# A change to a kernel

A Trainium2 kernel in raw Bass. Each change is traced through the code before it is run; then its result is given, and at the end why.

## The inputs

From the reference program:

~~~python
kernel_name = 'mk_macaron_d1_jaxref_r4_59a0f5'
~~~

The reference program's inputs, by name, type and shape:

~~~text
L0_attn_x: float32 [8, 1024, 256]
L0_attn_W: float32 [256, 256]
L0_attn_k_norm_w: float32 [16]
L0_attn_o_norm_w: float32 [256]
L0_attn_o_norm_b: float32 [256]
L0_attn_eta_raw: float32 [16]
L0_attn_lam_logit: float32 [16]
L0_ffn_wf: float32 [256, 256]
L0_ffn_uf: float32 [256, 256]
L0_ffn_bf: float32 [256]
L0_ffn_wi: float32 [256, 256]
L0_ffn_ui: float32 [256, 256]
L0_ffn_bi: float32 [256]
L0_ffn_wc: float32 [256, 256]
L0_ffn_uc: float32 [256, 256]
L0_ffn_bc: float32 [256]
L0_ffn_wo: float32 [256, 256]
L0_ffn_uo: float32 [256, 256]
L0_ffn_bo: float32 [256]
L0_ffn_in_c: float32 [256]
~~~

## The kernel

This version passes the check below. Parts that the changes do not touch are left out, as marked.

~~~python
from contextlib import ExitStack
import concourse.bass as bass
from concourse import mybir
F32 = mybir.dt.float32
I32 = mybir.dt.int32
ALU = mybir.AluOpType
ACT = mybir.ActivationFunctionType
AX = mybir.AxisListType
P = 128
B, L, D, H = 8, 1024, 256, 16
HD = D // H
KT = D // P
NB = L // P
C = 8
SUB = C // 2
CH = P // C
VH = HD // 2
LN_EPS = 1e-5
RMS_EPS = 1.1920928955078125e-07
MAGIC = float(0x5F3759DF)
EF_W = P * 2 * HD
KG_W = P * HD
ROW = EF_W + KG_W + P
WF, WI, WC, WO, WS, UF, UI, UC, UO = range(9)
class Link:
    def __init__(self, eng, sem, base):
        self.eng, self.sem, self.at = eng, sem, base
    def __call__(self, ins):
        ins.then_inc(self.sem, 1)
        self.at = self.at + 1
        return self.at
    def wait(self):
        self.eng.wait_ge(self.sem, self.at)
    def wait_pos(self):
        wait_pos(self.eng, self.sem, self.at)
RSQRT_OPS = 11
LN_OPS = RSQRT_OPS + 1
def rsqrt(eng, link, y, x, a, src, eps, scale, ops):
    for k in ops:
        if k == 0:
# ... lines 41 to 52 left out
class LayerNorm:
    def __init__(self, stats, unread, name, sem):
# ... lines 55 to 58 left out
        self.found, self.applied = sem(f"{name}_found"), sem(f"{name}_applied")
    def sums(self, act, n, src, tiles):
        def mean(b):
            act.activation(self.unread[:, b % 2, :], src[:, b, :], ACT.Copy, scale=-1.0 / D,
                           accum_out=self.neg_mean[:, b:b + 1]).then_inc(self.summed, 1)
        def distance(b):
            act.wait_ge(self.summed, 8 * n + b + 1)
            wait_pos(act, self.spread, 8 * n + b - 1)
            act.activation(self.unread[:, 2 + b % 2, :], src[:, b, :], ACT.Square, bias=self.neg_mean[:, b:b + 1],
                           accum_out=self.total[:, b:b + 1]).then_inc(self.spread, 1)
        if tiles[0] == 0:
            wait_pos(act, self.found, LN_OPS * n)
        wait_pos(act, self.summed, 8 * n + tiles[0])
        for b in tiles:
            mean(b)
            if b > tiles[0]:
                distance(b - 1)
        distance(tiles[-1])
    def coefficients(self, dve, n, ops=range(LN_OPS)):
        link = Link(dve, self.found, n * LN_OPS + ops[0])
        if ops[0] == 0:
            dve.wait_ge(self.spread, 8 * (n + 1))
            wait_pos(dve, self.applied, 8 * n)
        link.wait_pos()
        rsqrt(dve, link, self.rs, self.x, self.a, self.total, LN_EPS, 1.0 / D, [k for k in ops if k < RSQRT_OPS])
        if ops[-1] == RSQRT_OPS:
            link.wait()
            link(dve.tensor_tensor(self.nm, self.neg_mean, self.rs, ALU.mult))
    def coefficients_bn(self, dve, n, src, stats):
# ... lines 88 to 98 left out
        link(dve.scalar_tensor_tensor(out=self.nm, in0=stats[:, :, 6], scalar=-1.0, in1=self.rs,
                                      op0=ALU.mult, op1=ALU.mult))
    def apply(self, act, n, dst, src, tiles):
        act.wait_ge(self.found, (n + 1) * LN_OPS)
        for b in tiles:
            act.activation(dst[:, b, :], src[:, b, :], ACT.Identity, bias=self.nm[:, b:b + 1],
                           scale=self.rs[:, b:b + 1]).then_inc(self.applied, 1)
class Block:
# ... lines 107 to 109 left out
        self.real = not self.fixed or 0 <= self.n < NB
        self.landed = 16 * (u + 1) if self.fixed else 16 * u + 16
    def ahead(self, d):
        q = (self.p + d) % 2
        return Block(self.u + (self.p + d - q) // 2, q)
    @property
    def reuses(self):
        return not self.fixed or self.n >= 2
def wait_pos(eng, sem, value):
    if not isinstance(value, int) or value > 0:
        eng.wait_ge(sem, value)
def build(nc, x, weights, cols, rows, lanes, out):
    ctx = ExitStack()
    with ctx:
        def sb(name, shape):
            return ctx.enter_context(nc.sbuf_tensor(name, shape, F32))[:]
        def sem(name):
            return ctx.enter_context(nc.semaphore(name))
        x1_d = nc.dram_tensor("x1_scratch", (NB, P, B, D), F32).ap()
        efk_d = nc.dram_tensor("efk_scratch", (NB, P, ROW), F32).ap()
# ... lines 130 to 144 left out
        def rows_of(k):
            return io[:, k * B * D:(k + 1) * B * D].rearrange("p (b d) -> p b d", b=B)
        xn, xt = rows_of(0), [rows_of(3), rows_of(4)]
# ... lines 148 to 161 left out
        sums = prod_v[:, 0:CH * 2 * HD].rearrange("p (n w) -> p n w", w=2 * HD)
        def part(n, w=B * D):
            return area[:, n * B * D:n * B * D + w]
# ... lines 165 to 168 left out
        def alpha_of(buf):
            return buf[:, EF_W + KG_W:ROW]
        def diagonal(v, m):
            return v[:, :, m * C:m * C + (C - m - 1) * (C + 1) + 1:C + 1]
        ps = [ctx.enter_context(nc.psum_tensor(f"ps{k}", [P, 512], F32))[:] for k in range(8)]
# ... lines 174 to 177 left out
        GATES = [(w, u, j * D + m * P, m) for w, u, j in ((WF, UF, 0), (WI, UI, 1)) for m in range(KT)]
        CAND = [(WC, UC, m * P, m) for m in range(KT)]
        XMM = [(0, w, col, m, k) for w, _, col, m in GATES for k in range(KT)] + \
              [(1, w, col, m, k) for w, _, col, m in CAND for k in range(KT)]
        CMM = [(0, u, col, m, k) for _, u, col, m in GATES for k in range(KT)] + \
              [(1, u, col, m, k) for _, u, col, m in CAND for k in range(KT)]
        NX, FI = len(XMM), len(GATES) * KT
        class Ffn:
            def __init__(self, tag, tr_b, ct_b, h_b, freed):
# ... lines 187 to 193 left out
                self.h_read, self.h_act, self.x_done = sem(f"{tag}_h_read"), sem(f"{tag}_h_act"), sem(f"{tag}_x_done")
            def pe_front(self, pe, b, fills):
                for j in fills:
                    k, r = j // 2, j % 2
                    pe.wait_ge(self.ln.applied, 8 * b.n + 4 * r + 4)
                    if self.h_b[2] is self.tr_b[0]:
                        wait_pos(pe, self.h_read, 5 * (b.n - 1))
                    wait_pos(pe, self.xnT_done, 4 * b.n + j + 1 - len(self.tr_b))
                    for e in range(4):
                        mm = pe.transpose(self.tr_b[j % len(self.tr_b)][:, e * P:(e + 1) * P],
                                          xn[:, 4 * r + e, k * P:(k + 1) * P], ident)
                    mm.then_inc(self.tr_full, 1)
            def act_front(self, act, b, fills):
                for j in fills:
                    k, r = j // 2, j % 2
                    if j == 0 and b.reuses:
                        act.wait_ge(self.h_full, 4 * (b.n - 1))
                    act.wait_ge(self.tr_full, 4 * b.n + j + 1)
                    act.copy(xnT[b.p][:, k, 4 * r:4 * r + 4, :],
                             self.tr_b[j % len(self.tr_b)].rearrange("p (r c) -> p r c", r=4)).then_inc(self.xnT_done, 1)
            def act_apply(self, act, b, tiles):
                if tiles[0] == 0:
                    wait_pos(act, self.tr_full, 4 * b.n)
                self.ln.apply(act, b.n, xn, xt[b.p], tiles)
            def pe_step(self, pe, b, t, lo=0, hi=2 * NX):
                q = t % 2
                banks = (fi_b[q], g_b[q])
                full = (self.fi_full, self.g_full)
                for x in range(lo, hi):
                    if t == 0 and x >= NX:
                        break
                    g, w, col, m, k = (XMM + CMM)[x]
                    if x == 0:
                        if t == 0:
                            pe.wait_ge(self.xnT_done, 4 * (b.n + 1))
                        if t < 2:
                            wait_pos(pe, self.h_read, 5 * (b.n - 1) + self.freed[t])
                        else:
                            pe.wait_ge(self.fi_read, 8 * b.n + t - 1)
                    if x == FI and t > 0:
                        wait_pos(pe, self.g_read, 8 * b.n + t - 1)
                    if x == NX:
                        pe.wait_ge(self.c_done, 8 * b.n + t)
                    rhs = xnT[b.p][:, k, t, :] if x < NX else cst[:, k * P:(k + 1) * P]
                    mm = pe.matmul(banks[g][:, col:col + P], wt[:, w, k, m * P:(m + 1) * P], rhs,
                                   start=(x in (0, FI)), stop=(k == KT - 1 and (t == 0 or x >= NX)),
                                   skip_group_check=True)
                    last = x + (NX if t == 0 else 0)
                    if last in (NX + FI - 1, 2 * NX - 1):
                        mm.then_inc(full[g], 1)
            def act_step(self, act, b, t, parts=(0, 1)):
                q = t % 2
                bias = bias0 if t == 0 else colv
                if 0 in parts:
                    self.act_fi(act, b, t, q, bias)
                if 1 in parts:
                    act.wait_ge(self.g_full, 8 * b.n + t + 1)
                    for m in range(KT):
                        a = act.activation(gates[q][:, 2, m * P:(m + 1) * P], g_b[q][:, m * P:(m + 1) * P], ACT.Tanh,
                                           bias=bias[:, 2, m:m + 1])
                    a.then_inc(self.g_read, 1)
# ... lines 255 to 263 left out
            def dve_step(self, dve, b, t):
                q = t % 2
                dve.wait_ge(self.fi_read, 8 * b.n + t + 1)
                if t == 0:
                    for m in range(KT):
                        a = dve.tensor_scalar(fc[:, m * P:(m + 1) * P], gates[q][:, 0, m * P:(m + 1) * P],
                                              colv[:, 3, m:m + 1], None, ALU.mult)
                else:
                    dve.wait_ge(self.c_done, 8 * b.n + t)
                    a = dve.tensor_tensor(fc, gates[q][:, 0, :], cst, ALU.mult)
                a.then_inc(self.products, 1)
                dve.wait_ge(self.g_read, 8 * b.n + t + 1)
                dve.tensor_tensor(ig, gates[q][:, 1, :], gates[q][:, 2, :], ALU.mult).then_inc(self.products, 1)
                dve.wait_ge(self.products, 2 * (8 * b.n + t + 1))
                dve.tensor_tensor(cst, fc, ig, ALU.add).then_inc(self.c_done, 1)
            def pe_cterm(self, pe, b):
                pe.wait_ge(self.c_done, 8 * b.n + 8)
                for k in range(KT):
                    mm = pe.matmul(self.ct_b[:, 0:D], cst[:, k * P:(k + 1) * P], wt[:, UO, k, :],
                                   start=(k == 0), stop=(k == KT - 1))
                mm.then_inc(self.ct_full, 1)
            def pe_h(self, pe, b, j, e):
                if e == 0:
                    if j == 0:
                        pe.wait_ge(self.fi_read, 8 * b.n + 8)
                    if j == 2:
                        if self.h_b[2] is self.tr_b[0]:
                            pe.wait_ge(self.xnT_done, 4 * (b.n + (2 if b.ahead(1).real else 1)))
                        else:
                            pe.wait_ge(self.g_read, 8 * b.n + 8)
                for k in range(KT):
                    mm = pe.matmul(self.h_b[j][:, e * D:(e + 1) * D], xnT[b.p][:, k, 2 * j + e, :], wt[:, WO, k, :],
                                   start=(e == 0 and k == 0), stop=(k == KT - 1), skip_group_check=True)
                if e == 1:
                    mm.then_inc(self.h_full, 1)
            def dve_cterm(self, dve, b):
                dve.wait_ge(self.ct_full, b.n + 1)
                dve.tensor_tensor(cterm, self.ct_b[:, 0:D], rowv[:, 0, :], ALU.add).then_inc(self.h_read, 1)
            def dve_h(self, dve, b, j):
                dve.wait_ge(self.h_full, 4 * b.n + j + 1)
                dve.wait_ge(self.h_read, 5 * b.n + 1)
                wait_pos(dve, self.x_done, 4 * b.n + j - 1)
                dve.tensor_tensor(hs[j % 2], self.h_b[j].rearrange("p (e d) -> p e d", e=2),
                                  cterm.unsqueeze(1).to_broadcast([P, 2, D]), ALU.add).then_inc(self.h_read, 1)
            def act_h(self, act, b, j):
                act.wait_ge(self.h_read, 5 * b.n + j + 2)
                act.activation(hs[j % 2], hs[j % 2], ACT.Tanh).then_inc(self.h_act, 1)
            def dve_x(self, dve, b, j):
                dve.wait_ge(self.h_act, 4 * b.n + j + 1)
                v = xt[b.p][:, 2 * j:2 * j + 2, :]
                dve.scalar_tensor_tensor(out=v, in0=hs[j % 2], scalar=0.5, in1=v,
                                         op0=ALU.mult, op1=ALU.add).then_inc(self.x_done, 1)
# ... lines 316 to 328 left out
        MS_OPS = 1 + RSQRT_OPS
        PR = 16
        ALPHA, DOTS, INNER = 2, C, 2 * (SUB - 1)
        ROWS = 2 * SUB
        SOLVE = ALPHA + DOTS + INNER + ROWS + INNER
        FILLS = C - 1 + SUB
        def by_head(v):
            return v.rearrange("p (g d) -> p g d", d=HD)
# ... lines 337 to 352 left out
        def prep_pool(pool, b, slot):
            n = b.n
            if slot == 1:
                pool.wait_ge(ln2.applied, 8 * (n + 1))
                pool.tensor_tensor(xt[b.p], xt[b.p], rowv[:, 2:3, :].to_broadcast([P, B, D]), ALU.add).then_inc(xb_done, 1)
            elif slot == 3:
                pool.wait_ge(pr_full, PR * n + 4)
# ... lines 360 to 435 left out
        def solve_act(act, b, piece):
            n, p = b.n, b.p
            k4 = kl[p].rearrange("p (n i) d -> p n i d", i=C)
            if piece == "square":
                act.wait_ge(pr_read, PR * (n + 1))
                act.activation(efk[p][:, EF_W:EF_W + KG_W], part(4 + p), ACT.Square).then_inc(squared, 1)
            elif piece[0] == "ef":
                i = piece[1]
                act.activation(ef_of(efk[p])[:, :, i, 0:HD], k4[:, :, i, :], ACT.Copy,
                               scale=lam_p[:, i:i + 1]).then_inc(scaled, 1)
            elif piece[0] == "kg":
                i = piece[1]
                if i == 0:
                    act.wait_ge(solved, SOLVE * n + DOTS + 1)
                act.activation(kg_of(efk[p]).rearrange("p (n i) d -> p n i d", i=C)[:, :, i, :], k4[:, :, i, :],
                               ACT.Copy, scale=gk[:, i:i + 1]).then_inc(scaled, 1)
        def fill(n, g):
            v = prod_g[:, g % 2, :]
            if g < C - 1:
                v = v[:, 0:CH * (C - 1 - g) * HD].rearrange("p (n i d) -> p n i d", i=C - 1 - g, d=HD)
            else:
                v = v.rearrange("p (n j w) -> p n j w", j=SUB, w=2 * HD)
            return v, FILLS * n + g + 1
        def drained(n, g):
            return SOLVE * n + (g + 1 if g < C - 1 else DOTS + ALPHA + INNER + 2 * (g - C + 1) + 1)
        def solve_pool(pool, b, fills):
            n, p = b.n, b.p
            k4 = kl[p].rearrange("p (n i) d -> p n i d", i=C)
            for g in fills:
                if g == 0:
                    pool.wait_ge(pr_read, PR * (n + 1))
                if g < 2:
                    wait_pos(pool, solved, drained(n - 1, FILLS - 2 + (FILLS + g) % 2))
                elif g == C - 1:
                    pool.wait_ge(solved, SOLVE * n + ALPHA + DOTS + INNER)
                else:
                    pool.wait_ge(solved, drained(n, g - 2))
                v, _ = fill(n, g)
                if g < C - 1:
                    m = g + 1
                    pool.tensor_tensor(v, k4[:, :, m:C, :], k4[:, :, 0:C - m, :], ALU.mult).then_inc(prods_g, 1)
                else:
                    i = SUB + g - (C - 1)
                    pool.tensor_tensor(v, ef_of(efk[p])[:, :, 0:SUB, :],
                                       dots[:, :, i, 0:SUB].unsqueeze(3).to_broadcast([P, CH, SUB, 2 * HD]),
                                       ALU.mult).then_inc(prods_g, 1)
        def solve_dve(dve, b, piece):
# ... lines 483 to 485 left out
            if piece == "alpha":
# ... lines 487 to 490 left out
                link(dve.tensor_scalar(alpha_of(efk[p]), alpha_of(efk[p]), gl[:, 0:1], 1.0, ALU.mult, ALU.add))
            elif piece[0] == "dots":
                m = piece[1]
                v, there = fill(n, m - 1)
                dve.wait_ge(prods_g, there)
                dve.tensor_reduce(diagonal(dots.rearrange("p n i j -> p n (i j)"), m), v, AX.X, ALU.add).then_inc(solved, 1)
            elif piece == "scale":
                dve.wait_ge(solved, base + C - 1)
                dve.tensor_tensor(dots, dots, glt[:].unsqueeze(1).to_broadcast([P, CH, C, C]), ALU.mult).then_inc(solved, 1)
            elif piece[0] == "inner":
                _, half, j = piece
                link = Link(dve, solved, base + ALPHA + DOTS + half * (INNER + ROWS) + 2 * j)
                rows_i, at = SUB - 1 - j, SUB * half + j
                if (half, j) == (0, 0):
                    dve.wait_ge(scaled, 2 * C * n + C)
                link.wait()
                prod = prod_v[:, 0:rows_i * CH * 2 * HD].rearrange("p (n i w) -> p n i w", i=rows_i, w=2 * HD)
                link(dve.tensor_tensor(prod, ef[:, :, at:at + 1, :].to_broadcast([P, CH, rows_i, 2 * HD]),
                                       dots[:, :, at + 1:at + 1 + rows_i, at:at + 1].to_broadcast([P, CH, rows_i, 2 * HD]),
                                       ALU.mult))
                link.wait()
                v = ef[:, :, at + 1:at + 1 + rows_i, :]
                link(dve.tensor_tensor(v, v, prod, ALU.add))
            elif piece[0] == "row":
                i = piece[1]
                g = C - 1 + i - SUB
# ... lines 517 to 519 left out
                dve.wait_ge(prods_g, there)
                link(dve.tensor_reduce(sums, v.rearrange("p n j w -> p n w j"), AX.X, ALU.add))
                link.wait()
                link(dve.tensor_tensor(ef[:, :, i, :], ef[:, :, i, :], sums, ALU.add))
        e0_in = sem("p2_e0_in")
        LAST = Block(NB // 2 - 1, 1)
        POOL_FILLS = {0: (0, 1), 1: (2,), 2: (3, 4), 3: (5, 6), 6: (7, 8), 7: (9, 10)}
        ACT_PIECES = {0: ["square"] + [("ef", i) for i in range(C)], 6: [("kg", i) for i in range(C)]}
        DVE_PIECES = {1: [(3, ("inner", 1, 1)), (3, ("inner", 1, 2)), (2, ("dots", 1))],
# ... lines 529 to 534 left out
                      8: [(2, ("row", SUB + 3)), (2, ("inner", 1, 0))]}
        def blocks(count):
            return [Block(i // 2, i % 2) for i in range(count)]
        def first_sp(sp):
            for b in blocks(NB + 1):
                solved_b, freed = b.ahead(-2), b.ahead(-1)
                if not b.real:
                    sp.wait_ge(x_out[0], 16 * (NB // 2))
                    sp.wait_ge(e_out[0], 16)
                    sp.wait_ge(ff.h_full, 4 * NB)
                    sp.dma_start(lane_buf(Block(0, 0)), efk_d[0]).then_inc(e0_in, 16)
                if freed.real:
                    sp.wait_ge(xb_done, freed.n + 1)
                    sp.dma_start(x1_d[freed.n], xt[freed.p]).then_inc(x_out[freed.p], 16)
                    if freed.ahead(2).real:
                        sp.wait_ge(x_out[freed.p], freed.landed)
                        sp.dma_start(xt[freed.p], x_v[freed.n + 2]).then_inc(x_in[freed.p], 16)
                if solved_b.real and b.real:
                    store_lanes(sp, solved_b)
        def store_lanes(sp, b):
# ... lines 555 to 557 left out
        def first_dve(dve):
            for b in blocks(NB):
                for t in range(9):
                    if t < 8 and b.real:
                        ff.dve_step(dve, b, t)
                    if t == 0 and b.ahead(-1).real:
                        for j in (2, 3):
                            ff.dve_h(dve, b.ahead(-1), j)
                        for j in (2, 3):
                            ff.dve_x(dve, b.ahead(-1), j)
                    if b.ahead(-1).real:
                        prep_dve(dve, b.ahead(-1), t)
                    if b.real and b.ahead(1).real and t == 6:
                        ff.ln.coefficients(dve, b.n + 1)
                    if t == 8:
                        ff.dve_cterm(dve, b)
                        for j in (0, 1):
                            ff.dve_h(dve, b, j)
                        for j in (0, 1):
                            ff.dve_x(dve, b, j)
                    for behind, piece in DVE_PIECES.get(t, ()):
                        if b.ahead(-behind).real:
                            solve_dve(dve, b.ahead(-behind), piece)
            for j in (2, 3):
                ff.dve_h(dve, LAST, j)
            for j in (2, 3):
                ff.dve_x(dve, LAST, j)
            prep_dve(dve, LAST, 0)
            for j in (1, 2):
# ... lines 587 to 592 left out
        def first_pool(pool):
            for b in blocks(NB):
                for t in range(8):
                    if b.ahead(-1).real:
                        prep_pool(pool, b.ahead(-1), t)
                    if b.ahead(-2).real:
                        solve_pool(pool, b.ahead(-2), POOL_FILLS.get(t, ()))
            solve_pool(pool, LAST.ahead(-1), (0, 1))
            prep_pool(pool, LAST, 1)
            prep_pool(pool, LAST, 3)
            solve_pool(pool, LAST.ahead(-1), (2,))
            prep_pool(pool, LAST, 5)
            solve_pool(pool, LAST.ahead(-1), range(3, C - 1))
        def first_pe(pe):
            for b in blocks(NB + 1):
                for t in range(8):
                    if b.real:
                        ff.pe_step(pe, b, t)
                    if t == 0 and b.ahead(-1).real:
                        for j in (2, 3):
                            for e in range(2):
                                ff.pe_h(pe, b.ahead(-1), j, e)
                    if b.ahead(-1).real:
                        prep_pe(pe, b.ahead(-1), t)
                if b.real:
                    for e in range(2):
                        ff.pe_h(pe, b, 0, e)
                    ff.pe_cterm(pe, b)
                    for e in range(2):
                        ff.pe_h(pe, b, 1, e)
                    if b.ahead(1).real:
                        ff.pe_front(pe, b.ahead(1), range(4))
        def act_norm(act, b, tiles):
            if tiles[0] == 0:
                act.wait_ge(x_in[b.p], b.landed)
            ff.ln.sums(act, b.n, xt[b.p], tiles)
        def first_act(act):
            for b in blocks(NB + 1):
                for t in range(8):
                    if b.real:
                        ff.act_step(act, b, t)
                    if t == 0 and b.ahead(-1).real:
                        for j in (2, 3):
                            ff.act_h(act, b.ahead(-1), j)
                    if b.ahead(-1).real:
                        prep_act(act, b.ahead(-1), t)
                    if b.ahead(-2).real:
                        for piece in ACT_PIECES.get(t, ()) if b.real or t == 0 else ():
                            solve_act(act, b.ahead(-2), piece)
                    if b.real and b.ahead(1).real:
                        if t in (4, 5):
                            act_norm(act, b.ahead(1), range(4 * (t - 4), 4 * (t - 4) + 4))
                        if t == 7:
                            ff.act_apply(act, b.ahead(1), range(8))
                if b.real:
                    if b.ahead(1).real:
                        ff.act_front(act, b.ahead(1), range(4))
                    for j in (0, 1):
                        ff.act_h(act, b, j)
        st_b, py_b = ps[4:6], ps[7]
        fg = Ffn("f2", [ps[6]], py_b, [fi_b[0], fi_b[1], g_b[0], g_b[1]], (4, 5))
        e_in, x1_in, o_out = by_turns("p2_e_in"), by_turns("p2_x1_in"), by_turns("p2_out")
        def lane_buf(b):
            return io[:, 0:ROW] if b.fixed and b.n == 0 else efk[1 - b.p]
        def lanes_in(b):
            if b.fixed and b.n == 0:
                return e0_in, 16
            return e_in[1 - b.p], b.ahead(-1).landed
        ln3 = LayerNorm(stats_buf[1], prod_g[:, 0, 0:4 * D].rearrange("p (k d) -> p k d", d=D), "p2_ln", sem)
        p_done, r_done, f_done, v_raw, v_done, s_kept, s_full, y_done = (
            sem(f"p2_{k}") for k in ("p_done", "r_done", "f_done", "v_raw", "v_done", "s_kept", "s_full", "y_done"))
        yt_full, yt_read, post_done = (sem(f"p2_{k}") for k in ("yt_full", "yt_read", "post_done"))
        PW = C * HD * (HD + 1)
        prods = area[:, 0:PW].rearrange("p (j v d) -> p j v d", j=C, d=HD + 1)
        at = PW
        vout = [area[:, at + h * C * P:at + (h + 1) * C * P].rearrange("p (j c) -> p j c", j=C) for h in range(2)]
        at += 2 * C * P
        kept = [area[:, at + h * P:at + (h + 1) * P] for h in range(2)]
        at += 2 * P
        wrow = [area[:, at + p * KG_W:at + (p + 1) * KG_W] for p in range(2)]
        wb = [w.rearrange("p (n j v) -> p n j v", j=C, v=HD) for w in wrow]
        at += 2 * KG_W
        ytok = area[:, at:at + B * D]
        yb = ytok.rearrange("p (b d) -> p b d", b=B)
        SLOTS = 4 * CH
        STEP = 7
        H0 = 8 * STEP
        A_LAG, D_LAG = (0, 1), 2
        def steps_of(j):
            return slice(SUB * j, SUB * (j + 1))
        def delta_dve(dve, b, ch, h, j):
            c, cols_h = CH * b.n + ch, slice(VH * h, VH * (h + 1))
            if j == 0:
                if (ch, h) == (0, 0):
                    dve.wait_ge(*lanes_in(b))
                    if b.fixed and b.n == 1:
                        dve.wait_ge(scaled, 2 * C * (NB - 1))
                dve.wait_ge(s_full, 2 * c + h + 1)
                dve.tensor_tensor(prods[:, :, cols_h, 0:HD],
                                  st_b[h][:, 0:P].rearrange("p (v d) -> p v d", d=HD).unsqueeze(1).to_broadcast([P, C, VH, HD]),
                                  ef_of(lane_buf(b))[:, ch, :, 0:HD].unsqueeze(2).to_broadcast([P, C, VH, HD]), ALU.mult) \
                   .then_inc(p_done, 1)
                dve.wait_ge(f_done, 2 * c + h + 1)
                dve.wait_ge(p_done, 2 * c + h + 1)
            dve.tensor_reduce(wb[b.p][:, ch, steps_of(j), cols_h], prods[:, steps_of(j), cols_h, :],
                              AX.X, ALU.add).then_inc(r_done, 1)
        def delta_pool(pool, b, ch, h, j):
            c = CH * b.n + ch
            kg = kg_of(lane_buf(b)).rearrange("p (n i) d -> p n i d", i=C)[:, ch]
            pool.wait_ge(r_done, 4 * c + 2 * h + j + 1)
            pool.tensor_tensor(vout[h][:, steps_of(j), :].rearrange("p j (v d) -> p j v d", d=HD),
                               kg[:, steps_of(j), :].unsqueeze(2).to_broadcast([P, SUB, VH, HD]),
# ... lines 705 to 710 left out
        def copy_f(act, b, ch, h):
            c, cols_h = CH * b.n + ch, slice(VH * h, VH * (h + 1))
            if (ch, h) == (0, 0):
                act.wait_ge(*lanes_in(b))
                if b.fixed and b.n == 0:
                    act.wait_ge(pr_full, PR * NB)
                if b.reuses:
                    act.wait_ge(yt_full, 4 * (b.n - 1))
            wait_pos(act, r_done, 4 * (c - 1) + 2 * h + 2)
            act.copy(prods[:, :, cols_h, HD:HD + 1].rearrange("p j v o -> p j (v o)"),
                     ef_of(lane_buf(b))[:, ch, :, HD + VH * h:HD + VH * (h + 1)]).then_inc(f_done, 1)
        def delta_act(act, b, ch, h, j):
            c = CH * b.n + ch
            if j == 0:
                act.wait_ge(p_done, 2 * c + h + 1)
                act.activation(kept[h], st_b[h][:, 0:P], ACT.Copy, scale=lam_p[:, C - 1:C]).then_inc(s_kept, 1)
                if h == 0:
                    copy_f(act, b, ch, 1)
                elif ch + 1 < CH:
                    copy_f(act, b, ch + 1, 0)
                elif b.ahead(1).real:
                    copy_f(act, b.ahead(1), 0, 0)
        def delta_pe(pe, b, ch, h, j):
            c = CH * b.n + ch
            if j == 0:
                pe.wait_ge(s_kept, 2 * c + h + 1)
                pe.wait_ge(v_raw, 2 * c + h + 1)
                for i in range(1, SUB):
                    pe.matmul(st_b[h][:, 0:P], ident, vout[h][:, i, :], start=(i == 1), stop=False)
            else:
                pe.wait_ge(v_done, 4 * c + 2 * h + 1)
                for i in range(SUB, C):
                    pe.matmul(st_b[h][:, 0:P], ident, vout[h][:, i, :], start=False, stop=False)
                pe.wait_ge(v_done, 4 * c + 2 * h + 2)
                pe.matmul(st_b[h][:, 0:P], ident, vout[h][:, 0, :], start=False, stop=True).then_inc(s_full, 1)
        def post_dve(dve, b, s):
            if s in (0, 1):
                if s == 0:
                    dve.wait_ge(r_done, 4 * CH * (b.n + 1))
                    dve.wait_ge(v_done, 4 * CH * (b.n + 1))
                rows_s = slice(s * P // 2, (s + 1) * P // 2)
                v = by_head(wrow[b.p])[:, rows_s, :]
                dve.tensor_tensor(v, v, alpha_of(lane_buf(b))[:, rows_s].unsqueeze(2).to_broadcast([P, P // 2, HD]), ALU.mult) \
                   .then_inc(y_done, 1)
            for ln, first in ((ln3, 21), (fg.ln, 45)):
                if first <= s < first + LN_OPS // 2:
                    ln.coefficients(dve, b.n, range(2 * (s - first), 2 * (s - first) + 2))
        def post_pool(pool, b, s):
            n, p = b.n, b.p
            if 28 <= s < 36:
                r = s - 28
                pool.wait_ge(ln3.applied, 8 * n + r + 1)
                pool.tensor_tensor(yb[:, r, :], yb[:, r, :], rowv[:, 1, :], ALU.mult).then_inc(post_done, 1)
            if 36 <= s < 44:
                r = s - 36
                if r == 0:
                    pool.wait_ge(x1_in[p], b.landed)
                pool.wait_ge(post_done, 16 * n + r + 1)
                pool.tensor_tensor(xt[p][:, r, :], xt[p][:, r, :], yb[:, r, :], ALU.add).then_inc(post_done, 1)
        def post_pe(pe, b, s):
            if s in (3, 5, 8, 11):
                j = (3, 5, 8, 11).index(s)
                if j == 0:
                    pe.wait_ge(y_done, 2 * (b.n + 1))
                    if b.fixed and b.n == 0:
                        pe.wait_ge(pr_read, PR * NB)
                    wait_pos(pe, fg.h_read, 5 * (b.n - 2) + 1)
                wait_pos(pe, yt_read, 4 * b.n + j)
                v = wrow[b.p].rearrange("p (t v) -> p v t", v=HD)
                for e in range(4):
                    mm = pe.transpose(py_b[:, e * P:(e + 1) * P], v[:, 4 * j + e, :], ident)
                mm.then_inc(yt_full, 1)
            if 59 <= s < 63:
                fg.pe_front(pe, b, range(s - 59, s - 58))
        def post_act(act, b, s):
            if s in (4, 6, 9, 12):
                j = (4, 6, 9, 12).index(s)
                wait_pos(act, post_done, 16 * b.n)
                if b.fixed and b.n == 0:
                    act.wait_ge(solved, SOLVE * NB)
                act.wait_ge(yt_full, 4 * b.n + j + 1)
                act.copy(ytok.rearrange("p (g v) -> p v g", v=HD)[:, 4 * j:4 * j + 4, :],
                         py_b.rearrange("p (e g) -> p e g", e=4)).then_inc(yt_read, 1)
            if 13 <= s < 21:
                if s == 13:
                    act.wait_ge(yt_read, 4 * (b.n + 1))
                ln3.sums(act, b.n, yb, range(s - 13, s - 12))
            if 27 <= s < 35:
                ln3.apply(act, b.n, yb, yb, range(s - 27, s - 26))
            if 37 <= s < 45:
                act.wait_ge(post_done, 16 * b.n + 8 + (s - 37) + 1)
                if b.fixed and b.n == 0:
                    act.wait_ge(ff.ln.spread, 8 * NB)
                fg.ln.sums(act, b.n, xt[b.p], range(s - 37, s - 36))
            if 51 <= s < 59:
                fg.act_apply(act, b, range(s - 51, s - 50))
            if 60 <= s < 64:
                fg.act_front(act, b, range(s - 60, s - 59))
        def ffn_pe(pe, b, s):
            if s < H0:
                t, k = s // STEP, s % STEP
                if b.fixed and (b.n, s) == (0, 0):
                    pe.wait_ge(ff.h_read, 5 * NB)
                    pe.wait_ge(ff.g_read, 8 * NB)
                fg.pe_step(pe, b, t, 2 * NX * k // STEP, 2 * NX * (k + 1) // STEP)
            else:
                k = s - H0
                if k == 3:
                    fg.pe_cterm(pe, b)
                fg.pe_h(pe, b, k // 2, k % 2)
        def ffn_act(act, b, s):
            if b.fixed and (b.n, s) == (0, 0):
                act.wait_ge(ff.c_done, 8 * NB)
            for part in (0, 1):
                if STEP <= s - A_LAG[part] <= H0 and (s - A_LAG[part]) % STEP == 0:
                    fg.act_step(act, b, (s - A_LAG[part]) // STEP - 1, (part,))
            if s in (H0 + 5, H0 + 6, H0 + 7):
                fg.act_h(act, b, s - H0 - 5)
        def ffn_dve(dve, b, s):
            if b.fixed and (b.n, s) == (0, 0):
                dve.wait_ge(ff.x_done, 4 * NB)
                dve.wait_ge(ff.ct_full, NB)
            if STEP <= s - D_LAG <= H0 and (s - D_LAG) % STEP == 0:
                fg.dve_step(dve, b, (s - D_LAG) // STEP - 1)
            if s == H0 + 4:
                fg.dve_cterm(dve, b)
                fg.dve_h(dve, b, 0)
            if s == H0 + 5:
                fg.dve_h(dve, b, 1)
            if s == H0 + 6:
                fg.dve_x(dve, b, 0)
                fg.dve_h(dve, b, 2)
        def rest_act(act, b, s):
            if s == 1:
                fg.act_h(act, b, 3)
        def rest_dve(dve, b, s):
            if s == 0:
                fg.dve_x(dve, b, 1)
                fg.dve_h(dve, b, 3)
            if s in (1, 2):
                fg.dve_x(dve, b, s + 1)
        def slots(eng, delta, post, ffn, rest=None, solve=None):
            for b in blocks(NB + 3):
                for s in range(SLOTS):
                    if b.real:
                        delta(eng, b, s // 4, (s // 2) % 2, s % 2)
                    if solve and b.n == 0:
                        for behind, piece in LAST_PIECES[solve].get(s, ()):
                            if solve == "dve":
                                solve_dve(eng, LAST.ahead(-behind), piece)
                            elif solve == "act":
                                solve_act(eng, LAST.ahead(-behind), piece)
                            else:
                                solve_pool(eng, LAST.ahead(-behind), (piece,))
                    if rest and b.ahead(-3).real:
                        rest(eng, b.ahead(-3), s)
                    if post and b.ahead(-1).real:
                        post(eng, b.ahead(-1), s)
                    if ffn and b.ahead(-2).real:
                        ffn(eng, b.ahead(-2), s)
        def spread(pieces, at, step):
            return {at + step * k: [v] for k, v in enumerate(pieces)}
        LAST_PIECES = {
            "act": {0: [(1, ("kg", i)) for i in range(C)], 4: [(0, "square")]} |
                   spread([(0, ("ef", i)) for i in range(C)], 5, 1) |
                   spread([(0, ("kg", i)) for i in range(C)], 36, 1),
            "pool": spread([(1, g) for g in range(C - 1, FILLS)] + [(0, g) for g in range(C - 1)], 0, 3) |
                    spread([(0, g) for g in range(C - 1, FILLS)], 39, 3),
            "dve": spread([(1, ("row", SUB + k)) for k in range(SUB)], 3, 3) |
                   spread([(0, ("dots", m)) for m in range(1, C - 1)], 17, 3) |
                   {13: [(1, ("inner", 1, 0))], 14: [(1, ("inner", 1, 1))], 15: [(1, ("inner", 1, 2))],
                    33: [(0, ("dots", C - 1)), (0, "scale")], 34: [(0, "alpha")],
                    35: [(0, ("inner", 0, 0))], 36: [(0, ("inner", 0, 1))], 37: [(0, ("inner", 0, 2))]} |
                   spread([(0, ("row", SUB + k)) for k in range(SUB)], 42, 3) |
                   spread([(0, ("inner", 1, j)) for j in range(SUB - 1)], 53, 2),
        }
        w_in, v_in, id_z, id_d, cs, ca, cu, cb = (sem(f"set_{s}") for s in
                                                  ("w_in", "v_in", "id_zero", "ident", "vec", "act", "uc", "gc"))
        with nc.Block() as block:
            @block.sync
            def _(sp):
                for p in range(2):
                    sp.dma_start(xt[p], x_v[p]).then_inc(x_in[p], 16)
                sp.dma_start(colv[:], cols).then_inc(v_in, 16)
                sp.dma_start(lanev[:], lanes).then_inc(v_in, 16)
                sp.dma_start(rowv[:], rows.rearrange("(o r) d -> o r d", o=1).to_broadcast([P, 4, D])).then_inc(v_in, 16)
                for w in range(9):
                    sp.dma_start(wt[:, w], weights[w].rearrange("(k p) m -> p k m", p=P)).then_inc(w_in, 16)
            @block.gpsimd
            def _(pool):
                nc.gpsimd.memset(ident[:], 0.0).then_inc(id_z, 1)
                pool.wait_ge(id_z, 1)
                nc.gpsimd.affine_select(out=ident[:], in_=ident[:], compare_op=ALU.not_equal, fill=1.0, base=0,
                                        pattern=[[-1, P]], channel_multiplier=1).then_inc(id_d, 1)
            @block.scalar
            def _(act):
                act.wait_ge(v_in, 48)
                nc.scalar.activation(sc[:, 0:1], lanev[:, 0:1], ACT.Sigmoid).then_inc(ca, 1)
                nc.scalar.activation(sc[:, 1:2], lanev[:, 1:2], ACT.Tanh).then_inc(ca, 1)
                act_norm(act, Block(0, 0), range(8))
                ff.act_apply(act, Block(0, 0), range(8))
                ff.act_front(act, Block(0, 0), range(4))
            @block.tensor
            def _(pe):
                pe.wait_ge(w_in, 16 * 9)
                pe.wait_ge(v_in, 48)
                for g, u in enumerate((UF, UI, UC)):
                    for m in range(KT):
                        for k in range(KT):
                            mm = pe.matmul(ps[0][:, g * KT + m:g * KT + m + 1], wt[:, u, k, m * P:(m + 1) * P],
                                           colv[:, 3, k:k + 1], start=(k == 0), stop=(k == KT - 1))
                mm.then_inc(cu, 1)
                pe.wait_ge(id_d, 1)
                ff.pe_front(pe, Block(0, 0), range(4))
            @block.vector
            def _(dve):
                link = Link(dve, cs, 0)
                dve.wait_ge(ca, 2)
                link(dve.tensor_scalar(sc[:, 2:3], sc[:, 0:1], -1.0 / HD, 1.0 / HD, ALU.mult, ALU.add))
                link(dve.tensor_copy(lam_p[:, 0:1], sc[:, 0:1]))
                link.wait()
                link(dve.tensor_tensor(gk[:, C - 1:C], sc[:, 2:3], sc[:, 1:2], ALU.mult))
                link.wait()
                link(dve.tensor_copy(gl[:, 0:1], gk[:, C - 1:C]))
                for i in range(1, C):
                    link(dve.tensor_tensor(lam_p[:, i:i + 1], lam_p[:, i - 1:i], sc[:, 0:1], ALU.mult))
                    link(dve.tensor_tensor(gk[:, C - 1 - i:C - i], gk[:, C - i:C - i + 1], sc[:, 0:1], ALU.mult))
                    link.wait()
                    link(dve.tensor_copy(gl[:, i:i + 1], gk[:, C - 1 - i:C - i]))
                link(dve.memset(glt[:], 0.0))
                link(dve.memset(dots, 0.0))
                link.wait()
                for m in range(1, C):
                    link(dve.tensor_copy(diagonal(glt[:].rearrange("p i j -> p (i j)").unsqueeze(1), m),
                                         gl[:, m:m + 1].unsqueeze(2).to_broadcast([P, 1, C - m])))
                ff.ln.coefficients(dve, 0)
                dve.wait_ge(cu, 1)
                link(dve.tensor_tensor(bias0[:], ps[0][:, 0:3 * KT].rearrange("p (g m) -> p g m", m=KT),
                                       colv[:, 0:3, :], ALU.add))
        with nc.Block() as block:
            @block.sync
            def _(sp):
                first_sp(sp)
                sp.wait_ge(x_out[1], 16 * (NB // 2))
                sp.dma_start(xt[1], x1_d[1]).then_inc(x1_in[1], 16)
                store_lanes(sp, LAST.ahead(-1))
                sp.wait_ge(e_out[0], 16 * (NB // 2))
                sp.wait_ge(e_out[1], 16)
                sp.dma_start(efk[0], efk_d[1]).then_inc(e_in[0], 16)
                store_lanes(sp, LAST)
                sp.wait_ge(e_out[1], 16 * (NB // 2))
                sp.dma_start(efk[1], efk_d[2]).then_inc(e_in[1], 16)
                sp.wait_ge(y_done, 2)
                sp.dma_start(xt[0], x1_d[0]).then_inc(x1_in[0], 16)
                for b in blocks(NB + 3)[2:]:
                    nxt, left = b.ahead(1), b.ahead(-3)
                    if nxt.real:
                        sp.wait_ge(y_done, 2 * b.n)
                        sp.dma_start(lane_buf(nxt), efk_d[nxt.n]).then_inc(lanes_in(nxt)[0], 16)
                    if left.real:
                        sp.wait_ge(fg.x_done, 4 * (left.n + 1))
                        sp.dma_start(out_v[left.n], xt[left.p]).then_inc(o_out[left.p], 16)
                        if left.ahead(2).real:
                            sp.wait_ge(o_out[left.p], left.landed)
                            sp.dma_start(xt[left.p], x1_d[left.n + 2]).then_inc(x1_in[left.p], 16)
                for p in range(2):
                    sp.wait_ge(o_out[p], 16 * (NB // 2))
            @block.vector
            def _(dve):
                first_dve(dve)
                dve.wait_ge(ff.h_read, 5 * NB)
                for h in range(2):
                    dve.memset(st_b[h][:, 0:P], 0.0).then_inc(s_full, 1)
                slots(dve, delta_dve, post_dve, ffn_dve, rest_dve, "dve")
            @block.gpsimd
            def _(pool):
                first_pool(pool)
                slots(pool, delta_pool, post_pool, None, None, "pool")
            @block.scalar
            def _(act):
                first_act(act)
                copy_f(act, Block(0, 0), 0, 0)
                slots(act, delta_act, post_act, ffn_act, rest_act, "act")
            @block.tensor
            def _(pe):
                first_pe(pe)
                slots(pe, delta_pe, post_pe, ffn_pe)
def kernel(**a):
    import numpy as np
    import concourse.bacc as bacc
    from concourse.bass_utils import run_bass_kernel_spmd
    g = {k: np.asarray(v) for k, v in a.items()}
    f = "L0_ffn_"
    names = [f + "wf", f + "wi", f + "wc", f + "wo", "L0_attn_W", f + "uf", f + "ui", f + "uc", f + "uo"]
    arrays = {
        "x": np.ascontiguousarray(g["L0_attn_x"]),
        "weights": np.ascontiguousarray(np.stack([g[n].T for n in names])),
        "cols": np.ascontiguousarray(np.stack([g[f + n].reshape(KT, P) for n in ("bf", "bi", "bc", "in_c")])
                                     .transpose(2, 0, 1)),
        "rows": np.ascontiguousarray(np.stack([g[f + "bo"], g["L0_attn_o_norm_w"], g["L0_attn_o_norm_b"],
                                               np.tile(g["L0_attn_k_norm_w"], H)])),
        "lanes": np.ascontiguousarray(np.stack([np.tile(g["L0_attn_lam_logit"], B),
                                                np.tile(g["L0_attn_eta_raw"], B)]).T),
    }
    nc = bacc.Bacc("TRN2", target_bir_lowering=False, num_devices=1)
    args = [nc.dram_tensor(k, v.shape, mybir.dt.from_np(v.dtype), kind="ExternalInput").ap()
            for k, v in arrays.items()]
    out = nc.dram_tensor("out_0", (B, L, D), F32, kind="ExternalOutput").ap()
# ... lines 1019 to 1022 left out
~~~

## The check

Each version is built for the chip and then run in the instruction-level simulator with its race detector on. The run must end, and the outputs must be finite and agree with the reference within bounds. A version can fail by a data race, a semaphore race, a deadlock, NaN or inf, wrong values, a read of memory that it has not written, or a refusal by the build. The simulator fills memory that was never written with NaN and refuses most reads of bytes that still belong to an earlier tile.

## Change 1, to the kernel above

~~~diff
--- before.py
+++ after.py
@@ -677,6 +677,19 @@
         SLOTS = 4 * CH
         STEP = 7
         H0 = 8 * STEP
+        TAIL = 2
+        PER = 3
+        AT_TURN = 2
+        AT_SUMS = AT_TURN + 5
+        AT_NORM = AT_SUMS + 8
+        AT_APPLY = AT_NORM + LN_OPS // PER
+        AT_MUL = AT_APPLY + 1
+        AT_ADD = AT_MUL + 8
+        AT_SUMS2 = AT_ADD + 1
+        AT_NORM2 = AT_SUMS2 + 8
+        AT_APPLY2 = AT_NORM2 + LN_OPS // PER
+        AT_FRONT = AT_APPLY2 + 3
+        AT_FFN = AT_FRONT + 5
         A_LAG, D_LAG = (0, 1), 2
         def steps_of(j):
             return slice(SUB * j, SUB * (j + 1))
@@ -752,24 +765,24 @@
                 v = by_head(wrow[b.p])[:, rows_s, :]
                 dve.tensor_tensor(v, v, alpha_of(lane_buf(b))[:, rows_s].unsqueeze(2).to_broadcast([P, P // 2, HD]), ALU.mult) \
                    .then_inc(y_done, 1)
-            for ln, first in ((ln3, 21), (fg.ln, 45)):
-                if first <= s < first + LN_OPS // 2:
-                    ln.coefficients(dve, b.n, range(2 * (s - first), 2 * (s - first) + 2))
+            for ln, first in ((ln3, AT_NORM), (fg.ln, AT_NORM2)):
+                if first <= s < first + LN_OPS // PER:
+                    ln.coefficients(dve, b.n, range(PER * (s - first), PER * (s - first) + PER))
         def post_pool(pool, b, s):
             n, p = b.n, b.p
-            if 28 <= s < 36:
-                r = s - 28
+            if AT_MUL <= s < AT_MUL + 8:
+                r = s - AT_MUL
                 pool.wait_ge(ln3.applied, 8 * n + r + 1)
                 pool.tensor_tensor(yb[:, r, :], yb[:, r, :], rowv[:, 1, :], ALU.mult).then_inc(post_done, 1)
-            if 36 <= s < 44:
-                r = s - 36
+            if AT_ADD <= s < AT_ADD + 8:
+                r = s - AT_ADD
                 if r == 0:
                     pool.wait_ge(x1_in[p], b.landed)
                 pool.wait_ge(post_done, 16 * n + r + 1)
                 pool.tensor_tensor(xt[p][:, r, :], xt[p][:, r, :], yb[:, r, :], ALU.add).then_inc(post_done, 1)
         def post_pe(pe, b, s):
-            if s in (3, 5, 8, 11):
-                j = (3, 5, 8, 11).index(s)
+            if AT_TURN <= s < AT_TURN + 4:
+                j = s - AT_TURN
                 if j == 0:
                     pe.wait_ge(y_done, 2 * (b.n + 1))
                     if b.fixed and b.n == 0:
@@ -780,32 +793,32 @@
                 for e in range(4):
                     mm = pe.transpose(py_b[:, e * P:(e + 1) * P], v[:, 4 * j + e, :], ident)
                 mm.then_inc(yt_full, 1)
-            if 59 <= s < 63:
-                fg.pe_front(pe, b, range(s - 59, s - 58))
+            if AT_FRONT <= s < AT_FRONT + 4:
+                fg.pe_front(pe, b, range(s - AT_FRONT, s - AT_FRONT + 1))
         def post_act(act, b, s):
-            if s in (4, 6, 9, 12):
-                j = (4, 6, 9, 12).index(s)
+            if AT_TURN < s <= AT_TURN + 4:
+                j = s - AT_TURN - 1
                 wait_pos(act, post_done, 16 * b.n)
                 if b.fixed and b.n == 0:
                     act.wait_ge(solved, SOLVE * NB)
                 act.wait_ge(yt_full, 4 * b.n + j + 1)
                 act.copy(ytok.rearrange("p (g v) -> p v g", v=HD)[:, 4 * j:4 * j + 4, :],
                          py_b.rearrange("p (e g) -> p e g", e=4)).then_inc(yt_read, 1)
-            if 13 <= s < 21:
-                if s == 13:
+            if AT_SUMS <= s < AT_SUMS + 8:
+                if s == AT_SUMS:
                     act.wait_ge(yt_read, 4 * (b.n + 1))
-                ln3.sums(act, b.n, yb, range(s - 13, s - 12))
-            if 27 <= s < 35:
-                ln3.apply(act, b.n, yb, yb, range(s - 27, s - 26))
-            if 37 <= s < 45:
-                act.wait_ge(post_done, 16 * b.n + 8 + (s - 37) + 1)
+                ln3.sums(act, b.n, yb, range(s - AT_SUMS, s - AT_SUMS + 1))
+            if AT_APPLY <= s < AT_APPLY + 4:
+                ln3.apply(act, b.n, yb, yb, range(2 * (s - AT_APPLY), 2 * (s - AT_APPLY) + 2))
+            if AT_SUMS2 <= s < AT_SUMS2 + 8:
+                act.wait_ge(post_done, 16 * b.n + 8 + (s - AT_SUMS2) + 1)
                 if b.fixed and b.n == 0:
                     act.wait_ge(ff.ln.spread, 8 * NB)
-                fg.ln.sums(act, b.n, xt[b.p], range(s - 37, s - 36))
-            if 51 <= s < 59:
-                fg.act_apply(act, b, range(s - 51, s - 50))
-            if 60 <= s < 64:
-                fg.act_front(act, b, range(s - 60, s - 59))
+                fg.ln.sums(act, b.n, xt[b.p], range(s - AT_SUMS2, s - AT_SUMS2 + 1))
+            if AT_APPLY2 <= s < AT_APPLY2 + 4:
+                fg.act_apply(act, b, range(2 * (s - AT_APPLY2), 2 * (s - AT_APPLY2) + 2))
+            if AT_FRONT < s <= AT_FRONT + 4:
+                fg.act_front(act, b, range(s - AT_FRONT - 1, s - AT_FRONT))
         def ffn_pe(pe, b, s):
             if s < H0:
                 t, k = s // STEP, s % STEP
@@ -813,9 +826,11 @@
                     pe.wait_ge(ff.h_read, 5 * NB)
                     pe.wait_ge(ff.g_read, 8 * NB)
                 fg.pe_step(pe, b, t, 2 * NX * k // STEP, 2 * NX * (k + 1) // STEP)
-            else:
+            elif s < H0 + 8:
                 k = s - H0
                 if k == 3:
+                    if b.ahead(1).real:
+                        pe.wait_ge(yt_read, 4 * (b.n + 2))
                     fg.pe_cterm(pe, b)
                 fg.pe_h(pe, b, k // 2, k % 2)
         def ffn_act(act, b, s):
@@ -824,7 +839,7 @@
             for part in (0, 1):
                 if STEP <= s - A_LAG[part] <= H0 and (s - A_LAG[part]) % STEP == 0:
                     fg.act_step(act, b, (s - A_LAG[part]) // STEP - 1, (part,))
-            if s in (H0 + 5, H0 + 6, H0 + 7):
+            if H0 + 5 <= s < H0 + 9:
                 fg.act_h(act, b, s - H0 - 5)
         def ffn_dve(dve, b, s):
             if b.fixed and (b.n, s) == (0, 0):
@@ -834,23 +849,12 @@
                 fg.dve_step(dve, b, (s - D_LAG) // STEP - 1)
             if s == H0 + 4:
                 fg.dve_cterm(dve, b)
-                fg.dve_h(dve, b, 0)
-            if s == H0 + 5:
-                fg.dve_h(dve, b, 1)
-            if s == H0 + 6:
-                fg.dve_x(dve, b, 0)
-                fg.dve_h(dve, b, 2)
-        def rest_act(act, b, s):
-            if s == 1:
-                fg.act_h(act, b, 3)
-        def rest_dve(dve, b, s):
-            if s == 0:
-                fg.dve_x(dve, b, 1)
-                fg.dve_h(dve, b, 3)
-            if s in (1, 2):
-                fg.dve_x(dve, b, s + 1)
-        def slots(eng, delta, post, ffn, rest=None, solve=None):
-            for b in blocks(NB + 3):
+            if H0 + 6 <= s < H0 + 10:
+                fg.dve_x(dve, b, s - H0 - 6)
+            if H0 + 4 <= s < H0 + 8:
+                fg.dve_h(dve, b, s - H0 - 4)
+        def slots(eng, delta, post, ffn, solve=None):
+            for b in blocks(NB + 2):
                 for s in range(SLOTS):
                     if b.real:
                         delta(eng, b, s // 4, (s // 2) % 2, s % 2)
@@ -862,12 +866,13 @@
                                 solve_act(eng, LAST.ahead(-behind), piece)
                             else:
                                 solve_pool(eng, LAST.ahead(-behind), (piece,))
-                    if rest and b.ahead(-3).real:
-                        rest(eng, b.ahead(-3), s)
                     if post and b.ahead(-1).real:
                         post(eng, b.ahead(-1), s)
-                    if ffn and b.ahead(-2).real:
-                        ffn(eng, b.ahead(-2), s)
+                    if ffn:
+                        for behind in (2, 1):
+                            at = s - AT_FFN + SLOTS * (behind - 1)
+                            if b.ahead(-behind).real and 0 <= at < SLOTS + TAIL:
+                                ffn(eng, b.ahead(-behind), at)
         def spread(pieces, at, step):
             return {at + step * k: [v] for k, v in enumerate(pieces)}
         LAST_PIECES = {
@@ -962,8 +967,8 @@
                 sp.dma_start(efk[1], efk_d[2]).then_inc(e_in[1], 16)
                 sp.wait_ge(y_done, 2)
                 sp.dma_start(xt[0], x1_d[0]).then_inc(x1_in[0], 16)
-                for b in blocks(NB + 3)[2:]:
-                    nxt, left = b.ahead(1), b.ahead(-3)
+                for b in blocks(NB + 2)[2:]:
+                    nxt, left = b.ahead(1), b.ahead(-2)
                     if nxt.real:
                         sp.wait_ge(y_done, 2 * b.n)
                         sp.dma_start(lane_buf(nxt), efk_d[nxt.n]).then_inc(lanes_in(nxt)[0], 16)
@@ -981,16 +986,16 @@
                 dve.wait_ge(ff.h_read, 5 * NB)
                 for h in range(2):
                     dve.memset(st_b[h][:, 0:P], 0.0).then_inc(s_full, 1)
-                slots(dve, delta_dve, post_dve, ffn_dve, rest_dve, "dve")
+                slots(dve, delta_dve, post_dve, ffn_dve, "dve")
             @block.gpsimd
             def _(pool):
                 first_pool(pool)
-                slots(pool, delta_pool, post_pool, None, None, "pool")
+                slots(pool, delta_pool, post_pool, None, "pool")
             @block.scalar
             def _(act):
                 first_act(act)
                 copy_f(act, Block(0, 0), 0, 0)
-                slots(act, delta_act, post_act, ffn_act, rest_act, "act")
+                slots(act, delta_act, post_act, ffn_act, "act")
             @block.tensor
             def _(pe):
                 first_pe(pe)
~~~

### Trace

1. Hunks in order.
 - Constants: AT_TURN=2, AT_SUMS=7, AT_NORM=15, AT_APPLY=19, AT_MUL=20, AT_ADD=28, AT_SUMS2=29, AT_NORM2=37, AT_APPLY2=41, AT_FRONT=44, AT_FFN=49, with SLOTS=64, H0=56.
 - `post_dve`: three coefficient ops per slot instead of two (`found`).
 - `post_pool`, `post_pe`, `post_act`: new slots, two apply tiles per slot (`yb`, `xt`, `xn`, `xnT`, ps[6], ps[7]).
 - `ffn_pe`: bounded at H0+8, a new `yt_read` wait before `pe_cterm` (ps[7]).
 - `ffn_act`, `ffn_dve`: the tail moves in, `rest_*` goes (`hs`, `h_read`, `h_act`, `x_done`).
 - `slots`: NB+2 rounds, ffn of two blocks per round.
 - SP loop: `left = b.ahead(-2)` (`xt`, `x_done`, `o_out`, `x1_in`).
 - Calls to `slots` lose an argument.

2. Ffn coverage. `at = s - AT_FFN + SLOTS * (behind - 1)`. In round i, block i-1 gets at 0..14 in slots 49..63. Block i-2 gets at 15..65 in slots 0..50. So each block sees 0..65 exactly once. In slots 49 and 50 both run, and `for behind in (2, 1)` puts the older block first. Block 7 starts in round 8 and ends in round 9, the last of `blocks(NB + 2)`. With at 64 or 65 the PE does nothing, ACT has h 3 at 64, VectorE has x 2 and x 3. No step is lost. The local `at` inside `slots` does not touch the outer `at`.

3. Coefficients in threes. Ranges are 0..2, 3..5, 6..8, 9..11. The Link starts at `n * LN_OPS + ops[0]`, and `link.wait_pos()` waits for all earlier ops. The last range passes [9, 10] to `rsqrt`, then `link.wait()` and `nm`. `rsqrt` is left out; it already receives the whole list in the first pass. Slot 15 waits `spread` 8(n+1), given by ACT in slot 14. Slot 37 waits for ACT slot 36. Closed.

4. Post chain, block n in round n+1.
 - PE transposes j in slot 2+j, waiting `yt_read` 4n+j, which ACT gives for j-1 in that slot from a transpose one slot earlier. No cycle.
 - `y_done` 2(n+1) comes from VectorE in slot 1.
 - Apply in slots 19..22 waits `found` 12(n+1) from slot 18; Pool multiply r waits `ln3.applied` 8n+r+1 at slot 20+r, with tiles already issued by 19+r//2.
 - Add r in slot 28+r waits `post_done` 16n+r+1, and all eight multiplies precede it. ACT sums r in slot 29+r waits 16n+8+r+1.
 - `xn` apply waits `tr_full` 4n at tile 0, so block n-1's transposes have left `xn`.
 - `pe_front` j=1 at slot 45 waits `applied` 8n+8, from ACT slot 44. ACT front j in slot 45+j follows transposes in 44+j.

5. Does `xnT[p]` get overwritten while block n-2 still reads it? ACT front j=0 waits `h_full` 4(n-1), all four h groups of block n-2. Those are at 57..63, round n slots 42..48, before round n+1 slot 45. For blocks 0 and 1, ACT already passed the `h_read` waits of the first phase's last h groups in `first_act`. Closed.

6. PSUM ps[7] is shared by y transposes and cterm. In round i, block i-1 transposes in slots 2..5, and block i-2 does cterm at 59, slot 44. The new wait `yt_read` 4(b.n+2), b.n = i-2, is 4i, exactly the four copies of block i-1. For block 7 there is no later block, and block 7's reads were awaited by block 6's cterm. The opposite direction: transposes of block n wait `fg.h_read` 5(n-2)+1, the cterm read of block n-2, issued in round n slot 45; the next transposes are in round n+1. Block n-1's cterm comes later, at round n+1 slot 44. This side closes as well. The Trainium skill's PSUM page warns that a bank collision between two engines is an error, and these waits keep the accesses apart.

7. The h tail. VectorE: cterm and h 0 at 60, h j at 60+j, x j at 62+j, with `dve_x` before `dve_h` in the slot. `dve_h` j waits `x_done` 4n+j-1: for j=2 that is x 0, at 62 just before it. For j=3 it is x 1 at 63. ACT h j at 61+j waits `h_read` 5n+j+2 from 60+j; x j at 62+j waits `h_act` from 61+j. PE finishes h j at 57+2j: h 3 at 63, where VectorE waits for it in the same slot. Can that loop? The PE's slot 48 needs only delta work of that slot, and every engine runs delta before ffn. No loop.

8. Reuse of gate banks across blocks. Next block's step 0 at slot 49 waits `h_read` 5(n-1)+4, covering cterm, h 0 (fi_b[0]), h 1, h 2 (g_b[0]). That is VectorE slot 47. Step 1 waits +5, slot 48. `cst` and `cterm`: VectorE waits `ct_full` before its cterm, and later `h_act`, so the next block's writes come after those reads. Within a block, PE reaches x=12 at 7t+3 and waits `c_done` 8n+t, from VectorE at 7t+2.

9. The first start, now round 1 slot 49. The (0,0) waits still fire at at=0. `io[:, 0:ROW]` (lane buffer 0) overlaps `xn` and the first 128 columns of `xt[0]`. The `xt[0]` load waits `y_done` 2, which follows `r_done` and `v_done` of block 0. The `xn` apply follows through `yt_read`, `post_done` and `found`. `prod_g` as scratch in slot 7 follows `solved` SOLVE*NB at the first ytok copy.

10. SP. b=2: waits `y_done` 4, loads lanes of 3 into efk[0] (block 1 finished with it), then waits `x_done` 4 (round 2 slot 50), stores block 0, waits `o_out`, loads block 2 into xt[0], needed in round 3 slot 28. The lane load precedes the `x_done` wait, so ACT's `copy_f` for block 3 at round 2 slot 62 is not blocked by it. b=9 stores block 7. The Trainium skill's DMA page asks for the full 16 before reuse, and `left.landed` asks for it. Closed.

11. Weighing. No fault follows from the printed lines. The riskiest new access is cterm into ps[7] a few slots from another block's transposes, closed by `pe.wait_ge(yt_read, 4 * (b.n + 2))` and the `fg.h_read` wait. Aliases in left-out lines and `rsqrt`'s body remain as residual risk. The forecast is a pass.

Verdict before the run: it passes the check (chance of passing: 85 in 100).

### Result

The version passed the check.

## Why change 1 passed

A near version deadlocked:

~~~text
DeadlockException: Deadlock detected!
simulate(): machine quiescent with 22 timeline(s) still parked — deadlock:
  core 0 I-15555: parked on SemWait { wait: SyncWait { sync_type: semaphore, id: 175, ant_name: Some("p2_s_kept"), wait_mode: sem_ge_imm, wait_value: Some(89), wait_reg: None }, receive_overhead_ns: 12 }
  core 0 I-2967: parked on SemWait { wait: SyncWait { sync_type: semaphore, id: 158, ant_name: Some("f2_x_done"), wait_mode: sem_ge_imm, wait_value: Some(1), wait_reg: None }, receive_overhead_ns: 7 }
[cut]
~~~

From that version to this one:

~~~diff
--- before.py
+++ after.py
@@ -850,8 +850,8 @@
             if s == H0 + 4:
                 fg.dve_cterm(dve, b)
+            if H0 + 6 <= s < H0 + 10:
+                fg.dve_x(dve, b, s - H0 - 6)
             if H0 + 4 <= s < H0 + 8:
                 fg.dve_h(dve, b, s - H0 - 4)
-            if H0 + 6 <= s < H0 + 10:
-                fg.dve_x(dve, b, s - H0 - 6)
         def slots(eng, delta, post, ffn, solve=None):
             for b in blocks(NB + 2):
~~~

The easiest place to break is the interleave of `dve_h` and `dve_x` on VectorE. `dve_h` for j waits `x_done` 4n+j-1. Its `hs[j % 2]` is free only after the update two groups earlier. In slot H0+6 the calls are `dve_x` for j=0 and `dve_h` for j=2, and the second needs `x_done` 4n+1, which only the first supplies. The block `if H0 + 6 <= s < H0 + 10:` stands above `if H0 + 4 <= s < H0 + 8:`, so the increment is issued before the wait.

The near version has these two blocks the other way round. VectorE then waits for an increment that stands behind its own wait. The message's wait for 1 on `f2_x_done` fits n=0, j=2, since 4·0+2-1=1.

Block 0 has at=62 in round 2, slot 47. The other printed wait, `p2_s_kept` 89, is 2c+h+1 with c=44, h=0, so block 2, ch 12, slot 48. That is most likely TensorE stalled behind it: ACT gives this count only after `p_done` from VectorE's slot 48.

The rule comes from the code and the message: a wait whose only increment comes later in the same engine's program never ends.

The trace in hindsight. The forecast was right. Step 7 decided it: it placed x 0 at 62 "just before it", ahead of h 2, and x 1 at 63 before h 3, which is the order the near version lost. One phrase in step 11 is off: cterm is not "a few slots" from another block's transposes, since by step 6 the transposes stand in slots 2..5 and cterm in slot 44, 39 slots after them and 22 before the next round's. The waits named there hold all the same. The recount agrees on the ffn range 0..65, `yt_read` 4i, `h_read` 5(n-1)+4 in slot 47, x=12 in 7t+3, and `copy_f` in slot 62. Step 3 leaned on the left-out body of `rsqrt`, and step 11 said that aliases in left-out lines remained. The pass settles both for the simulator; a chip run is not run.

To carry over. When a software pipeline's stages are moved into one slot of one engine, check for each wait whether its only increment is issued earlier in that same engine's program, down to the order of the calls within the slot.
